# A change to a kernel

A Trainium2 kernel in raw Bass. Each change is traced through the code before it is run; then its result is given, and at the end why.

## The inputs

From the reference program:

~~~python
kernel_name = 'mk_sandwich_d1_jaxref_r8_c51f67'
~~~

The reference program's inputs, by name, type and shape:

~~~text
L0_attn_hidden_states: float32 [1, 1024, 256]
L0_attn_q_a_w: float32 [192, 256]
L0_attn_q_a_ln_w: float32 [192]
L0_attn_q_b_w: float32 [3072, 192]
L0_attn_kv_a_w: float32 [1088, 256]
L0_attn_kv_a_ln_w: float32 [64]
L0_attn_kv_b_w: float32 [4096, 64]
L0_attn_o_w: float32 [256, 2048]
L0_attn_sp_q_w: float32 [256, 256]
L0_attn_sp_k_w: float32 [256, 256]
L0_attn_sp_v_w: float32 [256, 256]
L0_attn_sp_o_w: float32 [256, 256]
L0_attn_gate_w: float32 [2, 256]
L0_attn_gate_b: float32 [2]
L0_ffn_up_kernel: float32 [256, 1024]
L0_ffn_up_bias: float32 [1024]
L0_ffn_down_kernel: float32 [1024, 256]
L0_ffn_down_bias: float32 [256]
~~~

## The kernel

This version passes the check below. Parts that the changes do not touch are left out, as marked.

~~~python
from contextlib import ExitStack
import numpy as np
import concourse.bass as bass
from concourse import mybir
F32 = mybir.dt.float32
F32R = mybir.dt.float32r
I32 = mybir.dt.int32
ALU = mybir.AluOpType
ACT = mybir.ActivationFunctionType
AX = mybir.AxisListType.X
P = 128
S, HID = 1024, 256
H, NOPE, ROPE, DV = 16, 128, 64, 128
DQ = NOPE + ROPE
QR, LAT = 192, 64
PH, PD = 16, 16
# ... lines 17 to 19 left out
NP = H // 2
HALF = 512
# ... lines 22 to 24 left out
NW = 12
def prologue(nc, a, d, g):
# ... lines 27 to 40 left out
    with ExitStack() as ctx:
        def sb(name, shape, dt=F32):
            return ctx.enter_context(nc.sbuf_tensor(name, shape, dt))
        def sem(name):
            return ctx.enter_context(nc.semaphore(name))
        bank = [ctx.enter_context(nc.psum_tensor(f"a_bank{i}", [P, HALF], F32)) for i in range(8)]
# ... lines 47 to 71 left out
        ident, cpair, gates, xT, wst = g["ident"], g["cpair"], g["gates"], g["ctx67"], g["wst"]
# ... lines 73 to 103 left out
        def half_of(i):
            return slice(i * HALF, (i + 1) * HALF)
# ... lines 106 to 111 left out
        def _(sp):
# ... lines 113 to 124 left out
            for h in range(2):
                rows = heads[NOPE:DQ].rearrange("d (n two) r -> d n two r", two=2)[:, :, h, :]
                at = slice(64 * h, 64 * h + 64)
                sp.dma_start(wpe[at, :, 0:QR], rows).then_inc(s_wpe, 16)
                sp.dma_start(wpe[at, :, QR:256], rows[:, :, P:QR]).then_inc(s_wpe, 16)
            sp.dma_start(lnq[:, :], a["q_a_ln_w"].rearrange("(a n) -> a n", a=1).broadcast_to((P, QR))).then_inc(s_ln, 16)
            sp.dma_start(lnkv[:, :], a["kv_a_ln_w"].rearrange("(a n) -> a n", a=1).broadcast_to((P, LAT))).then_inc(s_ln, 16)
            sp.dma_start(gate_b[:, :], a["gate_b"].rearrange("(a n) -> a n", a=1).broadcast_to((P, 2))).then_inc(s_ln, 16)
# ... lines 133 to 135 left out
            sp.dma_start(g["cos"][:, :], a["rope"][0]).then_inc(s_const, 16)
            sp.dma_start(g["sin"][:, :], a["rope"][1]).then_inc(s_const, 16)
            for job in jobs:
                if job[0] == "spqk":
                    w, h = job[1:]
                    evacuated(sp, index[job])
                    for lo, t in enumerate(sp_stage(job)):
                        sp.dma_start(d["spqk"][w, lo, 0:P, half_of(h)], t.bitcast(F32)).then_inc(sp_stored, 16)
# ... lines 144 to 153 left out
        def _(pool):
            own = [0]
            def link(ins):
                own[0] += 1
                ins.then_inc(pool_own, 1)
                pool.wait_ge(pool_own, own[0])
# ... lines 160 to 176 left out
            pool.tensor_tensor(g["xl"][:, :, :], xT[:, :, :], g["xh"][:, :, :].bitcast(F32), ALU.subtract).then_inc(xl_ready, 1)
# ... lines 178 to 267 left out
        def _(act):
            for n, job in enumerate(jobs):
# ... lines 270 to 282 left out
                if job == ("spqk", 0, 0):
                    act.activation(g["xh"][:, :, :], xT[:, :, :], ACT.Copy).then_inc(xh_ready, 1)
# ... lines 285 to 291 left out
        def _(dve):
            own = [0]
            def link(ins):
                own[0] += 1
                ins.then_inc(dve_own, 1)
                dve.wait_ge(dve_own, own[0])
# ... lines 298 to 305 left out
            for q in range(2):
                dve.wait_ge(rstd_ready, q + 1)
                for t in range(4 * q, 4 * q + 4):
                    dve.tensor_scalar(xn[:, t, :], xn[:, t, :], mv[:, t, 0:1], rstd[:, t:t + 1],
                                      ALU.subtract, ALU.mult).then_inc(xn_ready, 1)
            def normalise(q):
# ... lines 312 to 318 left out
                for t in range(4 * q, 4 * q + 4):
                    ins = dve.scalar_tensor_tensor(m1[:, t, 0:QR], m1[:, t, 0:QR], rms[:, 0, t:t + 1],
# ... lines 321 to 324 left out
            for n, job in enumerate(jobs):
                kind = job[0]
                if kind in split:
                    his[0] += 1
                    dve.wait_ge(hi_ready, his[0])
                    src, hi = bank[n % 8], hi_of(job)
# ... lines 331 to 333 left out
                    else:
                        lo = (sp_stage(job)[1] if kind == "spqk" else
                              g["kyl" if kind == "cT" else "qm0l"][:, half_of(job[1])])
                        dve.tensor_tensor(lo, src[:, :], hi.bitcast(F32), ALU.subtract).then_inc(ev_dve, 1)
# ... lines 338 to 340 left out
                if kind == "proj1" and job[1] % 4 == 3:
# ... lines 342 to 348 left out
                    if q:
                        dve.wait_ge(s_ln, 48)
                        link(dve.tensor_tensor(gl[:, :, :], m1[:, :, 256:258],
                                               gate_b[:, :].unsqueeze(1).broadcast_to((P, NT, 2)), ALU.add))
                        link(dve.tensor_reduce(gmax[:, :], gl[:, :, :], AX, ALU.max))
                        dve.tensor_tensor(gl[:, :, :], gl[:, :, :], gmax[:, :].unsqueeze(2).broadcast_to((P, NT, 2)),
# ... lines 355 to 358 left out
                if job == ("lat1", 0):
                    dve.wait_ge(w0_hi, 1)
                    link(dve.tensor_tensor(wst[:, 0, 6:12, :].rearrange("p c j -> p (c j)"),
                                           wall[:, 0, :, :].rearrange("p c j -> p (c j)"),
                                           wst[:, 0, 0:6, :].rearrange("p c j -> p (c j)").bitcast(F32), ALU.subtract))
            dve.wait_ge(gexp, 1)
            link(dve.tensor_reduce(gsum[:, :], gl[:, :, :], AX, ALU.add))
            link(dve.reciprocal(gsum[:, :], gsum[:, :]))
            link(dve.tensor_tensor(gates[:, :, :], gl[:, :, :], gsum[:, :].unsqueeze(2).broadcast_to((P, NT, 2)),
                                   ALU.mult))
def pattern_weights(g):
    flat = [g["kxl_f"][:, 1, 0:HALF], g["kxl_f"][:, 1, HALF:S], g["kxh_f"][:, 1, 0:HALF]]
    return [t.rearrange("p (k n) -> p k n", n=HID) for t in flat]
ORDER = [0, 2, 3, 1]
UNIT_STEP = {0: 0, 2: 1, 3: 3, 1: 5}
# ... lines 374 to 379 stand in the diff
    [("sk", 0), ("sv", 0)],
    [("sk", 1), ("pm", 0)],
    [("pm", 1), ("P", 3), ("pm", 2)],
    [("pm", 3), ("pm", 4), ("sk", 2)],
    [("pm", 5), ("P", 1), ("pm", 6)],
    [("pm", 7), ("oT", 0), ("pm", 8), ("oT", 1)],
# ... lines 386 to 394 left out
BY_ACT = ("mT", "pT", "S", "oT", "vo", "o", "sv")
def unit_at(v, p):
    steps = UNIT_STEP if v else UNIT_FIRST
    return {at: u for u, at in steps.items()}.get(p) if v < NP else None
def x_steps(v):
# ... lines 400 to 402 left out
    for s in range(16):
        step = []
        if v <= NP:
            step.append(("T", s))
        if v < NP:
            step += [("pm", pm + i) for i in range(min(PM_STEP[s], 1))]
        if v <= NP:
            step.append(("M", s))
# ... lines 411 to 433 left out
def attention(nc, a, d, g):
# ... lines 435 to 439 left out
        for step in xs[v]:
# ... lines 441 to 443 left out
    with ExitStack() as ctx:
        def sb(name, shape, dt=F32):
            return ctx.enter_context(nc.sbuf_tensor(name, shape, dt))
        def sem(name):
            return ctx.enter_context(nc.semaphore(name))
        NX = 3
        xb = [ctx.enter_context(nc.psum_tensor(f"xb{i}", [P, 2, HALF], F32)) for i in range(NX)]
        pvm = ctx.enter_context(nc.psum_tensor("pvm", [P, HALF], F32))
        pvp = ctx.enter_context(nc.psum_tensor("pvp", [P, HALF], F32))
        kxh, kxl, kyh, kyl = g["kxh"], g["kxl"], g["kyh"], g["kyl"]
        qxh, qxl, qyh, qyl = g["qxh"], g["qxl"], g["qyh"], g["qyl"]
        wst = g["wst"]
        raw, rot, rc = g["raw"], g["rot"], g["rc"]
        em = g["em"]
        ep = sb("ep", [P, 8, HALF])
        acc = sb("acc", [P, 2, HALF])
        pq = sb("pq", [P, 2, 2, HALF], F32R)
        with nc.sbuf_tensor("pk_f", [P, 2, 2, S], F32) as pk_f:
            pass
        pk = sb("pk", [P, 2, 2, S], F32R)
# ... lines 464 to 466 left out
        mr = sb("mr", [P, S], F32R)
        mrp = sb("mrp", [4, HALF], F32R)
        m2 = sb("m2", [P, 2, 4, 2, 2])
        ms = sb("ms", [P, 2, 4, 65])
        m2p = sb("m2p", [P, 4, 4, 2])
        msp = sb("msp", [P, 4, 4])
        ctxr = sb("ctxr", [P, HALF])
# ... lines 474 to 481 stand in the diff
        SK = [(0, 0, (1,)), (0, 1, (0, 1)), (1, 1, (0, 1))]
        sk_out = [(g["qxh"][:, 1, HALF:S], g["qxl"][:, 1, HALF:S]), (g["qyh"][:, 1, :], g["qyl"][:, 1, :]),
                  (g["qxh"][:, 1, :], g["qxl"][:, 1, :])]
        vf = pk_f[:, 1, :, :].rearrange("p a b -> p (a b)")
        o_nat = em[:, :, :].rearrange("p a b -> p (a b)").rearrange("p (m n) -> p m n", m=2)
        oT = ep[:, :, :].rearrange("p a b -> p (a b)").rearrange("p (h n) -> p h n", n=HID)
# ... lines 488 to 495 stand in the diff
        vstored = sem("vstored")
        w_hi = sem("w_hi")
        w_lo = sem("w_lo")
        cleared = sem("cleared")
        zeroed = sem("zeroed")
        sel_set = sem("sel_set")
# ... lines 502 to 512 left out
        turned = [sem(f"turned{i}") for i in range(2)]
        sin_done = sem("sin_done")
        roped = sem("roped")
        rope_hi = sem("rope_hi")
        rope_lo = sem("rope_lo")
        mm_ready = sem("mm_ready")
        pm_ready = sem("pm_ready")
        mrow_in = sem("mrow_in")
        wraw_in = sem("wraw_in")
# ... lines 522 to 545 stand in the diff
        def x_wait(eng, v, tile):
            eng.wait_ge(x_ready, x_index[(v, *tile)] + 1)
        def x_emptied(eng, v, tile):
            if tile[0] in ("T", "M"):
                eng.wait_ge(ep_ready if tile[0] == "T" else em_ready, NS * (v - 1) + tile[1] + 1)
                return
            kind = tile[0] in BY_ACT
            n = sum(t[1] not in ("T", "M") and (t[1] in BY_ACT) == kind and i <= x_index[(v, *tile)]
                    for t, i in x_index.items())
            eng.wait_ge(x_act if kind else x_dve, n)
        def adds(it, q, kt):
            return 14 * it + 7 * q + max(kt, 1)
        def order_of(v, u):
            return 4 * v + ORDER.index(u)
        def half_of(i):
            return slice(i * HALF, (i + 1) * HALF)
# ... lines 562 to 564 left out
        def _(sp):
            def load_stacks(v):
                quad, b = v // 2, v % 2
                for w, cols in ((0, half_of(v % 2)), (1, slice(0, S))):
                    to = pk if w else pq
                    for j in range(2):
                        for slot in range(3):
                            lo = int(slot == (2 if w == 0 else 1))
                            src = d["spqk"][w, lo, 64 * quad:64 * quad + 64, cols].rearrange(
                                "(t j p) n -> j p t n", j=2, p=PD)[j]
                            at = 64 * j + PD * slot
                            sp.dma_start(to[at:at + PD, b, :, :].bitcast(F32), src).then_inc(stack_in[b], 16)
            def load_vp(v):
                to = vp[:, v % 2, :, :, :].rearrange("p t n e -> p (t n) e")
                sp.dma_start(to[:, :, 0:PD], d["vp"][v // 2].rearrange("p (g e) -> p g e", e=PD)).then_inc(vp_in[v % 2], 16)
            def load_weights(v):
                if v > 1:
                    sp.wait_ge(w_lo, v - 1)
                sp.dma_start(wraw[:, :, :].rearrange("p c j -> p (c j)"), d["wst"][v]).then_inc(wraw_in, 16)
            def load_minus_one(b):
                sp.wait_ge(sel_set, 3)
                for j in range(2):
                    row = 64 * j + 3 * PD
# ... lines 588 to 590 left out
            def store_pattern(i):
                w, m, halves = SK[i]
                x_emptied(sp, 0, ("sk", i))
                for lo, t in enumerate(sk_out[i]):
                    sp.dma_start(d["spqk"][w, lo, m * P:(m + 1) * P, halves[0] * HALF:(halves[-1] + 1) * HALF],
                                 t.bitcast(F32)).then_inc(sk_stored[i], 16)
            def first_slot():
                load_stacks(0)
                turn(0, ORDER[0])
                turn(0, ORDER[1])
# ... lines 601 to 604 left out
                for m in range(2):
                    sp.dma_start(spo_nat[m][:, :, 0:PD], a["sp_o_w"][m * P:(m + 1) * P, :].rearrange(
                        "p (g e) -> p g e", e=PD)).then_inc(spo_in, 16)
# ... lines 608 to 611 left out
                turn(0, ORDER[2])
                store_pattern(2)
                turn(0, ORDER[3])
                x_emptied(sp, 0, ("sv", 1))
                for q in range(4):
                    sp.dma_start(d["vp"][q].rearrange("p (t n) -> p t n", t=NT),
                                 vf.rearrange("p (t n) -> p t n", n=HID)[:, :, 64 * q:64 * q + 64]).then_inc(vstored, 16)
# ... lines 619 to 621 left out
            def turn(v, u):
                n = order_of(v, u)
                sp.wait_ge(raw_ready, n + 1)
                if n >= 2:
                    sp.wait_ge(roped, n - 1)
# ... lines 627 to 639 stand in the diff
                sp.wait_ge(pat_stored, 16 * PDIRECT)
# ... lines 641 to 654 stand in the diff
                    if v >= 2:
                        x_wait(sp, v - 1, ("T", NS - 1))
                    else:
                        for s in sk_stored:
                            sp.wait_ge(s, 32)
# ... lines 660 to 700 stand in the diff
            pool.memset(sums[:, :], 0.0).then_inc(cleared, 1)
            pool.memset(vp[:, :, :, :, PD:32], 1.0).then_inc(cleared, 1)
            pool.memset(ones[:, :], 1.0).then_inc(cleared, 1)
            pool.memset(ms[:, :, :, :], 0.0).then_inc(zeroed, 1)
            pool.memset(mr[:, :].bitcast(F32), 0.0).then_inc(zeroed, 1)
# ... lines 706 to 710 left out
            def rope(v, u):
                n = order_of(v, u)
                pool.wait_ge(turned[n % 2], 64 * (n // 2 + 1))
                pool.tensor_tensor(rot[:, n % 2, :], rot[:, n % 2, :], g["sin"][:, half_of(u % 2)],
                                   ALU.mult).then_inc(sin_done, 1)
# ... lines 716 to 718 left out
                else:
                    x_emptied(pool, v, ("P", u))
                pool.tensor_tensor(rc[:, n % 2, :], rc[:, n % 2, :], rot[:, n % 2, :], ALU.add).then_inc(roped, 1)
            def rope_lo_of(v, u):
                n = order_of(v, u)
                hi, lo = (qxh, qxl) if u < 2 else (kxh, kxl)
                half = half_of(u % 2)
                pool.wait_ge(rope_hi, n + 1)
                pool.tensor_tensor(lo[:, v % 2, half], rc[:, n % 2, :], hi[:, v % 2, half].bitcast(F32),
                                   ALU.subtract).then_inc(rope_lo, 1)
            def add(it, s):
# ... lines 730 to 734 left out
                if kt == 1:
                    if q == 1:
                        x_wait(pool, it + 1, ("S", 0))
                    elif it >= 1:
                        x_wait(pool, it + 1, ("S", 1))
                    else:
                        x_wait(pool, 0, ("vo", 3))
# ... lines 742 to 757 left out
        def _(act):
            def produce(v, u):
                tile, n = x_bank(v, ("P", u)), order_of(v, u)
                if n >= 2:
                    act.wait_ge(turned[n % 2], 64 * (n // 2))
# ... lines 763 to 766 left out
                if u < 2:
                    act.activation(qyh[:, v % 2, half_of(u)], tile[:, 1, :], ACT.Copy).then_inc(lat_hi, 1)
            def x_tile(v, tile):
# ... lines 770 to 772 left out
                x_wait(act, v, tile)
                src = x_bank(v, tile)
                if kind == "P":
                    produce(v, i)
                elif kind == "sk":
# ... lines 778 to 780 left out
                    act.activation(hi.rearrange("p (h n) -> p h n", h=n), src[:, 0:n, :], ACT.Copy).then_inc(sk_hi, 1)
# ... lines 782 to 784 left out
                elif kind == "T":
# ... lines 786 to 789 left out
                    act.activation(ep[:, j:j + 2, :], src[:, :, :], ACT.Exp, scale=PAT_SCALE).then_inc(ep_ready, 1)
                elif kind == "M":
# ... lines 792 to 797 left out
                    act.activation(em[:, j:j + 2, :], src[:, :, :], ACT.Exp, scale=MAIN_SCALE).then_inc(em_ready, 1)
                elif kind == "mT":
                    if (v, i) == (0, 0):
                        act.wait_ge(zeroed, 2)
                    act.activation(mr[0:65, half_of(i)], src[0:65, 0, :], ACT.Copy).then_inc(x_act, 1)
                elif kind == "pT":
                    if v:
                        act.wait_ge(mrow_in, 64 * v)
                    act.activation(mrp[:, :], src[0:4, 0, :], ACT.Copy).then_inc(x_act, 1)
                elif kind == "oT":
                    to = oT[:, 2 * i:2 * i + 2, :] if i < 8 else g["spoT"][:, 2 * (i - 8):2 * (i - 8) + 2, :]
                    act.activation(to.rearrange("p h n -> p (h n)"), src[:, 0, :], ACT.Copy).then_inc(x_act, 1)
                elif kind == "o":
# ... lines 811 to 813 left out
                    act.activation(em[:, i, :], src[:, 0, :], ACT.Copy).then_inc(x_act, 1)
                elif kind == "vo":
                    act.activation(vo_out[i][:, :], src[:, 0, :], ACT.Copy).then_inc(x_act, 1)
                elif kind == "S":
                    n = 2 * (v - 2) + 1 if i else 2 * (v - 1)
                    if n:
                        act.wait_ge(ctx_ready, n)
                    act.activation(sums[:, :], src[:, 0, :], ACT.Copy).then_inc(x_act, 1)
            def rope_hi_of(v, u):
                n = order_of(v, u)
                act.wait_ge(roped, n + 1)
                to = (qxh if u < 2 else kxh)[:, v % 2, half_of(u % 2)]
                act.activation(to, rc[:, n % 2, :], ACT.Copy).then_inc(rope_hi, 1)
            for v in slots:
                it = v - 1
                for s in range(NS):
                    if s == 1 and v >= 2 or s == 9 and 1 <= v <= NP:
                        n = 2 * (v - 2) + 1 if s == 1 else 2 * it
                        act.wait_ge(pvm_done, NT * (n + 1))
                        if n:
                            act.wait_ge(ctx_ready, n)
                            act.wait_ge(ctx_stored, 16 * min(n, DIRECT))
                        else:
                            act.wait_ge(vo_stored, 64)
                        act.activation(ctxr[:, :], pvm[:, :], ACT.Copy).then_inc(ctx_out, 1)
                    if s == 2 and v >= 2:
                        act.wait_ge(pvp_done, NT * (v - 1))
                        if v > 2:
                            act.wait_ge(pat_ready, v - 2)
                        act.activation(pvr[:, :], pvp[:, :], ACT.Copy).then_inc(pat_out, 1)
# ... lines 844 to 852 left out
        def _(dve):
            def produce(v, u):
                tile, n = x_bank(v, ("P", u)), order_of(v, u)
                half = half_of(u % 2)
# ... lines 857 to 859 left out
                if u < 2:
                    dve.tensor_tensor(rc[:, n % 2, :], tile[:, 0, :], g["cos"][:, half], ALU.mult).then_inc(cos_done, 1)
                    dve.wait_ge(lat_hi, 2 * v + u + 1)
                    dve.tensor_tensor(qyl[:, v % 2, half], tile[:, 1, :], qyh[:, v % 2, half].bitcast(F32),
                                      ALU.subtract).then_inc(x_dve, 1)
                else:
                    dve.tensor_tensor(rc[:, n % 2, :], tile[:, 0, :], g["cos"][:, half], ALU.mult).then_inc(x_dve, 1)
            def x_tile(v, tile):
# ... lines 868 to 877 left out
                x_wait(dve, v, tile)
                src = x_bank(v, tile)
                if kind == "pm":
                    t, tp, kt = i // 4, i // 2 % 2, i % 2
                    dve.tensor_reduce(m2p[:, t, 2 * tp:2 * tp + 2, kt], src[:, :, :], AX, ALU.max).then_inc(x_dve, 1)
                    if i == 15:
                        x_emptied(dve, v, tile)
                        if v:
                            x_wait(dve, v - 1, ("pT", 0))
                        dve.tensor_reduce(msp[:, :, :], m2p[:, :, :, :], AX, ALU.max).then_inc(pm_ready, 1)
                else:
                    q, t, kt = i // 8, i // 2 % 4, i % 2
                    dve.tensor_reduce(m2[:, q, t, :, kt], src[:, :, :], AX, ALU.max).then_inc(x_dve, 1)
                    if i % 8 == 7:
                        x_emptied(dve, v, tile)
# ... lines 893 to 996 stand in the diff
                    if weights_at(v, s):
                        dve.wait_ge(w_hi, v + 1)
                        dve.tensor_tensor(wst[:, (v + 1) % 2, 6:12, :].rearrange("p c j -> p (c j)"),
# ... lines 1000 to 1008 stand in the diff
                for n, (w, x) in enumerate(pairs):
                    mm = pe.matmul(out, w, x, start=(n == 0), stop=(n == len(pairs) - 1))
                return mm
            def paired(out, pairs, rows):
                for n, (w, x) in enumerate(pairs):
                    for h in range(2):
                        at = slice(64 * h, 64 * h + rows)
                        mm = pe.matmul(out[:, h, :], w[at, :], x[at, :], start=(n == 0), stop=(n == len(pairs) - 1))
                return mm
            def main_scores(it, s, out):
                q, kt, b = s // NT, s % NT, it % 2
                keys, queries = slice(kt * P, (kt + 1) * P), half_of(q)
                xkh, xkl, ykh, ykl = kxh[:, b, keys], kxl[:, b, keys], kyh[:, keys], kyl[:, keys]
                xqh, xql, yqh, yql = (t[:, b, queries] for t in (qxh, qxl, qyh, qyl))
                if s == 0:
                    pe.wait_ge(rope_lo, 4 * (it + 1))
                    x_emptied(pe, it, ("P", LAST))
                if s % NT == 0:
                    x_emptied(pe, it + q, ("mT", q))
# ... lines 1028 to 1032 left out
            def pattern_scores(it, s, out):
# ... lines 1034 to 1038 left out
                return paired(out, [(pk[:, b, tp, kt * P:(kt + 1) * P], pq[:, b, tp, :])], 3 * PD + 1)
            def main_values(it, s):
                q, kt = s // NT, s % NT
                if kt == 0 and (it or q):
                    pe.wait_ge(ctx_out, 2 * it + q)
# ... lines 1044 to 1048 left out
            def pattern_values(it, kt):
                if kt == 0:
                    pe.wait_ge(vp_in[it % 2], 16 * (it // 2 + 1))
                    if it:
                        pe.wait_ge(pat_out, it)
# ... lines 1054 to 1058 left out
            def x_tile(v, tile):
# ... lines 1060 to 1068 left out
                elif kind == "P":
# ... lines 1070 to 1072 left out
                    half = half_of(i % 2)
                    if i < 2:
                        qm0h, qm0l, qm1 = g["qm0h"][:, half], g["qm0l"][:, half], g["qm1"][:, half]
# ... lines 1076 to 1079 left out
                    else:
                        pairs = []
                        for k in range(NK):
                            xh, xl = g["xh"][:, k, half], g["xl"][:, k, half]
                            pairs += [(hi[4 + k], xh), (lo[4 + k], xh), (hi[4 + k], xl)]
                        mm = passes(out[:, 0, :], pairs)
                elif kind == "pm":
# ... lines 1087 to 1089 left out
                    mm = paired(out, [(pq[:, b, tp, t * P:(t + 1) * P], pk[:, b, tp, half_of(kt)])], 3 * PD)
                elif kind == "mm":
# ... lines 1092 to 1097 left out
                    queries, keys = slice(at, at + P), half_of(kt)
                    mm = paired(out, [(qxh[:, pair % 2, queries], kxh[:, pair % 2, keys]),
                                      (qyh[:, pair % 2, queries], kyh[:, keys])], 64)
                elif kind == "sk":
                    w, m, halves = SK[i]
                    for j, h in enumerate(halves):
                        mm = passes(out[:, j, :], [(spT[w][:, k, m * P:(m + 1) * P], xT[:, k, half_of(h)])
                                                   for k in range(NK)])
                elif kind == "sv":
                    for j in range(4):
                        t = 4 * i + j
                        mm = passes(out[:, j // 2, j % 2 * HID:(j % 2 + 1) * HID],
                                    [(xT[:, k, t * P:(t + 1) * P], spT[2][:, k, :]) for k in range(NK)])
                elif kind == "oT":
# ... lines 1112 to 1114 left out
                    for j in range(4):
                        r, m = 2 * i + j // 2, j % 2
                        if i < 8:
                            src = o_nat[:, m, r * DV:(r + 1) * DV]
                        else:
                            src = spo_nat[m][:, 4 * (r - 16):4 * (r - 15), :].rearrange("p h e -> p (h e)")
# ... lines 1121 to 1127 stand in the diff
                elif kind == "vo":
                    x_emptied(pe, 0, ("oT", 9))
                    for j in range(2):
                        for h in range(2):
                            hd = 2 * (2 * i + j) + h
                            mm = pe.matmul(out[64 * h:64 * h + 64, 0, j * HID:(j + 1) * HID], wv[:, hd, :],
# ... lines 1134 to 1142 left out
                elif kind == "S":
# ... lines 1144 to 1166 left out
def context_tile(g, pair):
    if pair >= 6:
        return g["ctx67"][:, pair - 6, :]
    return g[PAIRED[pair]][:, 0, :].bitcast(F32)
def pattern_tile(g, n):
    if n < NP - 2:
        return g["wst"][:, n // 3, 4 * (n % 3):4 * (n % 3) + 4, :].rearrange("p c j -> p (c j)").bitcast(F32)
    return g["raw"][:, n - (NP - 2), :]
def output_projection(pe, g, out, t):
    half, tq = divmod(t, 4)
# ... lines 1177 to 1183 left out
def epilogue(nc, a, d, g, out):
# ... lines 1185 to 1192 left out
    with ExitStack() as ctx:
        def sb(name, shape, dt=F32):
            return ctx.enter_context(nc.sbuf_tensor(name, shape, dt))
        def sem(name):
            return ctx.enter_context(nc.semaphore(name))
        bank = [ctx.enter_context(nc.psum_tensor(f"c_bank{i}", [P, HALF], F32)) for i in range(8)]
# ... lines 1199 to 1222 left out
        own = sem("c_own")
# ... lines 1224 to 1273 left out
        def _(pe):
# ... lines 1275 to 1278 left out
            for n, job in enumerate(jobs):
# ... lines 1280 to 1288 left out
                elif kind == "up":
                    q, m = job[1:]
                    half = slice(q * HALF, (q + 1) * HALF)
# ... lines 1292 to 1308 left out
        def _(act):
            ups = 0
            act.wait_ge(bias_in, 32)
            for n, job in enumerate(jobs):
# ... lines 1313 to 1316 left out
                if kind == "xT":
                    k, q = job[1:]
                    act.activation(x2h[:, k, q * HALF:(q + 1) * HALF], o[:, :], ACT.Copy).then_inc(x2_hi, 1)
# ... lines 1320 to 1333 left out
        def _(dve):
            count = [0]
            def link(ins):
                count[0] += 1
                ins.then_inc(own, 1)
                dve.wait_ge(own, count[0])
# ... lines 1340 to 1354 left out
            def mix(tiles):
                for stage in range(2):
                    for t in tiles:
# ... lines 1358 to 1364 left out
                        ins = dve.scalar_tensor_tensor(ya[:, t % 4, :], o[:, 0:HID], gates[:, t, 0:1], ya[:, t % 4, :],
# ... lines 1366 to 1388 left out
            def final_norm(q, stage):
# ... lines 1390 to 1394 left out
                elif stage == 1:
                    normalise(2, q, tiles(yf, 0), srcs).then_inc(ev_dve, 1)
                    evacuated(dve, index[("yT", 2 * q)])
                    dve.engine_nop().then_inc(ev_dve, 1)
# ... lines 1399 to 1402 left out
            def lo_of_input(q):
                for k in range(NK):
                    n = index[("xT", k, q)]
                    half = slice(q * HALF, (q + 1) * HALF)
# ... lines 1407 to 1435 left out
NAMES = {
# ... lines 1437 to 1440 left out
    "gate_w": "L0_attn_gate_w", "gate_b": "L0_attn_gate_b", "ffn_up": "L0_ffn_up_kernel",
    "up_bias": "L0_ffn_up_bias", "ffn_down": "L0_ffn_down_kernel", "down_bias": "L0_ffn_down_bias",
}
def build(nc, a, out):
    def scratch(name, shape, dt=F32):
        return nc.dram_tensor(name, shape, dt, kind="Internal").ap()
    d = {
        "wst": scratch("wst_d", (NP, P, 6 * P)),
        "spqk": scratch("spqk_d", (2, 2, HID, S)),
        "vp": scratch("vp_d", (4, P, NT * 64)),
# ... lines 1451 to 1456 stand in the diff
            return ctx.enter_context(nc.sbuf_tensor(name, shape, dt))
        g = {"ident": sb("ident", [P, P]), "gates": sb("gates", [P, NT, 2]), "mhalf": sb("mhalf", [P, 2 * NT])}
        with ExitStack() as inner:
            def sbi(name, shape, dt=F32):
                return inner.enter_context(nc.sbuf_tensor(name, shape, dt))
            def two_types(shapes):
                with ExitStack() as before:
# ... lines 1464 to 1478 stand in the diff
                "em": sbi("em", [P, 8, HALF]), "spoT": sbi("spoT", [P, 4, HID]),
            }
            attention(nc, a, d, g)
            epilogue(nc, a, d, g, out)
def constants():
    consts = np.zeros((P, P + 256), np.float32)
# ... lines 1485 to 1490 left out
    angle = np.outer(inv_freq, np.arange(S, dtype=f32)).astype(f32)
    c, s = np.cos(angle), np.sin(angle)
    rope = np.stack([np.concatenate([c] * 4), np.concatenate([-s, s] * 2)]).astype(f32)
    return consts, rope
def kernel(**inputs):
# ... lines 1496 to 1507 left out
    out = nc.dram_tensor("out_0", (1, S, HID), F32, kind="ExternalOutput").ap()
# ... lines 1509 to 1511 left out
~~~

## The check

Each version is built for the chip and then run in the instruction-level simulator with its race detector on. The run must end, and the outputs must be finite and agree with the reference within bounds. A version can fail by a data race, a semaphore race, a deadlock, NaN or inf, wrong values, a read of memory that it has not written, or a refusal by the build. The simulator fills memory that was never written with NaN and refuses most reads of bytes that still belong to an earlier tile.

## Change 1, to the kernel above

~~~diff
--- before.py
+++ after.py
@@ -374,6 +374,7 @@
 UNIT_FIRST = {0: 0, 2: 1, 3: 4, 1: 6}
 PM_STEP = [0, 0, 1, 1, 2, 1, 2, 2, 2, 2, 1, 1, 1, 0, 0, 0]
 MM_LATE = 9
+Q_STEP = [1, 1, 3, 1, 1, 1, 1, 0, 0, 0, 1, 1, 1, 2, 3, 3]
 FIRST = [
     [("P", 0)],
     [("P", 2)],
@@ -474,8 +475,10 @@
         sums = sb("sums", [P, HALF])
         pvr = sb("pvr", [P, HALF])
         prec = sb("prec", [P, HALF])
-        amax = sb("amax", [P, 32])
-        inv = sb("inv", [P, 32])
+        rs = sb("rs", [P, 2 * HALF // P])
+        prs = sb("prs", [P, 4 * HALF // P])
+        amax = sb("amax", [P, HALF // 32])
+        inv = sb("inv", [P, HALF // 32])
         wraw = sb("wraw", [P, 6, P])
         ident, cpair, xT = g["ident"], g["cpair"], g["ctx67"]
         spT = pattern_weights(g)
@@ -488,8 +491,8 @@
         wv = acc[:, :, :].rearrange("p a b -> p (a b)").rearrange("p (h l) -> p h l", l=LAT)
         spo_nat = [t[:, :].rearrange("p (g e) -> p g e", e=32) for t in (ctxr, sums)]
         vo_out = [ctxr, sums, pvr, prec]
-        natural = [g["cos"], g["sin"]]
-        code, absolute, sign = (g[n + "_f"][:, :] for n in ("qm0h", "qm0l", "qm1"))
+        natural, sign, absolute, code = (g["work_f"][:, i // 2, i % 2 * HALF:(i % 2 + 1) * HALF] for i in range(4))
+        quantized = g["work"][:, 1, HALF:S]
         neg_in = [sem(f"neg_in{i}") for i in range(2)]
         sk_hi = sem("sk_hi")
         sk_stored = [sem(f"sk_stored{i}") for i in range(3)]
@@ -522,24 +525,32 @@
         stack_in = [sem(f"stack_in{i}") for i in range(2)]
         vp_in = [sem(f"vp_in{i}") for i in range(2)]
         ctx_out = sem("ctx_out")
-        rec_part = sem("rec_part")
+        sum_in = sem("sum_in")
+        rec_done = sem("rec_done")
+        rec_stored = sem("rec_stored")
+        rec_in = sem("rec_in")
         ctx_ready = sem("ctx_ready")
         ctx_stored = sem("ctx_stored")
         pat_out = sem("pat_out")
-        pat_part = sem("pat_part")
+        psum_in = sem("psum_in")
+        prec_done = sem("prec_done")
+        prec_stored = sem("prec_stored")
+        prec_in = sem("prec_in")
         pat_ready = sem("pat_ready")
         pat_stored = sem("pat_stored")
         ow_in = sem("ow_in")
         spo_in = sem("spo_in")
         vo_stored = sem("vo_stored")
-        ffn_in = [sem(f"ffn_in{i}") for i in range(2)]
-        transposed = sem("transposed")
+        nat_in = sem("nat_in")
+        ffn_stored = sem("ffn_stored")
         q_own = sem("q_own")
         ctx_back = sem("ctx_back")
         block = ctx.enter_context(nc.Block())
-        DIRECT = 2 * NP - 4
+        DIRECT = 2 * NP - 2
         PDIRECT = NP - 2
         NSTACK = 12
+        QUANTIZE = 20
+        NBACK = 4 + PDIRECT + DIRECT + 8
         LAST = ORDER[3]
         def x_bank(v, tile):
             return xb[x_index[(v, *tile)] % NX]
@@ -627,13 +638,53 @@
                 for b in range(4):
                     o = b ^ 1
                     sp.dma_start(rot[32 * b:32 * b + 32, n % 2, :], raw[32 * o:32 * o + 32, n % 2, :]).then_inc(turned[n % 2], 16)
+            def load_natural(c):
+                k, half = c // 2, half_of(c % 2)
+                if c:
+                    sp.wait_ge(q_own, QUANTIZE * (c - 1) + 1)
+                if k < 2:
+                    sp.dma_start(natural, a["ffn_up"][k * P:(k + 1) * P, half]).then_inc(nat_in, 16)
+                else:
+                    rows = a["ffn_down"].rearrange("(k p) n -> p k n", p=P)[:, 2 * (c - 4):2 * (c - 3), :]
+                    sp.dma_start(natural.rearrange("p (k n) -> p k n", n=HID), rows).then_inc(nat_in, 16)
+            def store_ffn(c):
+                sp.wait_ge(q_own, QUANTIZE * (c + 1))
+                sp.dma_start(d["ffn"][c], code).then_inc(ffn_stored, 16)
             def load_ffn(c):
-                src = (a["ffn_up"][c * P:(c + 1) * P, :] if c < 2 else
-                       a["ffn_down"].rearrange("(k p) n -> p k n", p=P)[:, 4 * (c - 2):4 * (c - 1), :])
-                to = natural[c % 2][:, :]
-                if c >= 2:
-                    to = to.rearrange("p (k n) -> p k n", n=HID)
-                sp.dma_start(to, src).then_inc(ffn_in[c % 2], 16)
+                to = g["xh" if c < 4 else "xl"][:, c // 2 % 2, half_of(c % 2)]
+                sp.wait_ge(ffn_stored, 16 * (c + 1))
+                sp.dma_start(to.bitcast(F32), d["ffn"][c]).then_inc(ctx_back, 16)
+            def gather(n):
+                v, i = n // 2 + 1 + n % 2, n % 2
+                x_emptied(sp, v, ("S", i))
+                for h in range(2):
+                    sp.dma_start(rs[64 * h:64 * h + 64, :], sums[64 * h:64 * h + 1, :].rearrange(
+                        "o (p c) -> o p c", p=64)).then_inc(sum_in, 16)
+            def spread(n):
+                sp.wait_ge(rec_done, n + 1)
+                sp.dma_start(d["rec"][n].rearrange("h (p c) -> (h p) c", p=64), rs[:, :]).then_inc(rec_stored, 16)
+                sp.wait_ge(rec_stored, 16 * (n + 1))
+                for h in range(2):
+                    sp.dma_start(sums[64 * h:64 * h + 64, :], d["rec"][n, h:h + 1, :].broadcast_to((64, HALF))
+                                 ).then_inc(rec_in, 16)
+            def gather_pattern(it):
+                sp.wait_ge(pat_out, it + 1)
+                for hh in range(4):
+                    row = 32 * hh + PD
+                    sp.dma_start(prs[32 * hh:32 * hh + 32, :], pvr[row:row + 1, :].rearrange(
+                        "o (p c) -> o p c", p=32)).then_inc(psum_in, 16)
+            def spread_pattern(it):
+                sp.wait_ge(prec_done, it + 1)
+                sp.dma_start(d["prec"][it].rearrange("h (p c) -> (h p) c", p=32), prs[:, :]).then_inc(prec_stored, 16)
+                if it:
+                    sp.wait_ge(pat_ready, it)
+                    sp.wait_ge(pat_stored, 16 * min(it, PDIRECT))
+                else:
+                    sp.wait_ge(vo_stored, 64)
+                sp.wait_ge(prec_stored, 16 * (it + 1))
+                for hh in range(4):
+                    sp.dma_start(prec[32 * hh:32 * hh + 32, :], d["prec"][it, hh:hh + 1, :].broadcast_to((32, HALF))
+                                 ).then_inc(prec_in, 16)
             def load_epilogue():
                 for j in range(4):
                     sp.dma_start((rot if j < 2 else rc)[:, j % 2, :], d["vo"][j]).then_inc(ctx_back, 16)
@@ -641,14 +692,19 @@
                 for n in range(PDIRECT):
                     sp.dma_start(pattern_tile(g, n), d["pat"][n]).then_inc(ctx_back, 16)
                 x_wait(sp, NP - 1, ("M", NS - 1))
-                sp.wait_ge(ctx_stored, 16 * DIRECT)
-                for n in range(DIRECT):
+                sp.wait_ge(ctx_stored, 16 * (DIRECT - 2))
+                for n in range(DIRECT - 2):
                     half = half_of(n % 2)
                     sp.dma_start(context_tile(g, n // 2)[:, half], d["ctx"][n // 2, :, half]).then_inc(ctx_back, 16)
-                for c in (2, 3):
-                    sp.wait_ge(transposed, c - 1)
+                for c in range(7):
                     load_ffn(c)
-                sp.wait_ge(ctx_back, 16 * (4 + PDIRECT + DIRECT))
+            def load_last():
+                store_ffn(7)
+                sp.wait_ge(ctx_stored, 16 * DIRECT)
+                for n in range(DIRECT - 2, DIRECT):
+                    half = half_of(n % 2)
+                    sp.dma_start(context_tile(g, n // 2)[:, half], d["ctx"][n // 2, :, half]).then_inc(ctx_back, 16)
+                load_ffn(7)
             first_slot()
             for v in slots:
                 if 1 <= v < NP:
@@ -660,41 +716,57 @@
                     load_stacks(v)
                     if v + 1 < NP:
                         load_weights(v + 1)
+                if 1 <= v <= NP:
+                    load_natural(v - 1)
+                if 1 <= v < NP:
                     turn(v, ORDER[0])
                     turn(v, ORDER[1])
                     if v >= 2:
                         sp.wait_ge(pvp_done, NT * (v - 1))
                     load_vp(v)
+                if 2 <= v <= NP:
+                    store_ffn(v - 2)
                 if 3 <= v <= NP:
                     sp.wait_ge(pat_ready, v - 2)
                     sp.dma_start(d["pat"][v - 3], prec[:, :]).then_inc(pat_stored, 16)
+                if v >= 2:
+                    gather(2 * (v - 2) + 1)
+                    gather_pattern(v - 2)
+                if 1 <= v < NP:
+                    turn(v, ORDER[2])
+                if v >= 2:
+                    spread(2 * (v - 2) + 1)
+                    spread_pattern(v - 2)
+                if 1 <= v < NP:
+                    turn(v, ORDER[3])
                 if v == NP:
                     load_epilogue()
-                if 1 <= v < NP:
-                    for u in ORDER[2:]:
-                        turn(v, u)
-                if 2 <= v < NP:
+                if 2 <= v <= NP:
                     sp.wait_ge(ctx_ready, 2 * (v - 2) + 2)
                     sp.dma_start(d["ctx"][v - 2, :, HALF:S], ctxr[:, :]).then_inc(ctx_stored, 16)
                 if v == NP - 1:
                     sp.wait_ge(rope_lo, 4 * NP)
                     sp.wait_ge(sin_done, 4 * NP)
                     x_emptied(sp, NP - 1, ("P", LAST))
-                    load_ffn(0)
-                    load_ffn(1)
+                if 1 <= v <= NP:
+                    gather(2 * (v - 1))
+                    spread(2 * (v - 1))
+                if v == NP:
+                    load_last()
                 if v < NP:
                     x_emptied(sp, v, ("pT", 0))
                     for hh in range(4):
                         at = 64 * (hh % 2) + 3 * PD
                         sp.dma_start(pq[at:at + 1, v % 2, hh // 2, :].bitcast(F32),
                                      mrp[hh:hh + 1, :].bitcast(F32)).then_inc(mrow_in, 16)
-                if 1 <= v < NP - 1:
+                if 1 <= v < NP:
                     sp.wait_ge(ctx_ready, 2 * (v - 1) + 1)
                     sp.dma_start(d["ctx"][v - 1, :, 0:HALF], ctxr[:, :]).then_inc(ctx_stored, 16)
                 if v == 0:
                     for j in range(4):
                         x_emptied(sp, 0, ("vo", j))
                         sp.dma_start(d["vo"][j], vo_out[j][:, :]).then_inc(vo_stored, 16)
+            sp.wait_ge(ctx_back, 16 * NBACK)
         @block.gpsimd
         def _(pool):
             pool.memset(ctxr[:, :], 0.0).then_inc(cleared, 1)
@@ -893,104 +965,93 @@
                         if q == 0 and v == 0:
                             dve.wait_ge(zeroed, 2)
                         dve.tensor_reduce(ms[:, q, :, 0:65:64], m2[:, q, :, :, :], AX, ALU.max).then_inc(mm_ready, 1)
-            QUARTER = HALF // 4
-            def main_reciprocal(v, i, j):
-                n = 2 * (v - 2) + 1 if i else 2 * (v - 1)
-                cols = slice(j * QUARTER, (j + 1) * QUARTER)
-                if j == 0:
-                    x_emptied(dve, v, ("S", i))
-                dve.reciprocal(sums[:, cols], sums[:, cols]).then_inc(rec_part, 1)
-                if j == 3:
-                    dve.wait_ge(rec_part, 4 * (n + 1))
-                    dve.wait_ge(ctx_out, n + 1)
-                    to = ctxr[:, :]
-                    if n >= DIRECT:
-                        to = context_tile(g, n // 2)[:, half_of(n % 2)]
-                    dve.tensor_tensor(to, ctxr[:, :], sums[:, :], ALU.mult).then_inc(ctx_ready, 1)
-            def pattern_reciprocal(it, j):
-                cols = slice(j * QUARTER, (j + 1) * QUARTER)
-                if j == 0:
-                    dve.wait_ge(pat_out, it + 1)
-                    if it:
-                        dve.wait_ge(pat_ready, it)
-                        dve.wait_ge(pat_stored, 16 * min(it, PDIRECT))
-                    else:
-                        dve.wait_ge(vo_stored, 64)
-                    if it == PDIRECT:
-                        for t in turned:
-                            dve.wait_ge(t, 128 * NP)
-                    dve.stream_shuffle(prec[:, :], pvr[:, :], [i | 16 for i in range(32)]).then_inc(pat_part, 1)
-                    dve.wait_ge(pat_part, 5 * it + 1)
-                dve.reciprocal(prec[:, cols], prec[:, cols]).then_inc(pat_part, 1)
-                if j == 3:
-                    dve.wait_ge(pat_part, 5 * it + 5)
-                    to = prec[:, :] if it < PDIRECT else pattern_tile(g, it)
-                    dve.tensor_tensor(to, pvr[:, :], prec[:, :], ALU.mult).then_inc(pat_ready, 1)
+            def main_reciprocal(n):
+                dve.wait_ge(sum_in, 32 * (n + 1))
+                dve.reciprocal(rs[:, :], rs[:, :]).then_inc(rec_done, 1)
+            def main_division(n):
+                dve.wait_ge(rec_in, 32 * (n + 1))
+                dve.wait_ge(ctx_out, n + 1)
+                to = ctxr[:, :]
+                if n >= DIRECT:
+                    to = context_tile(g, n // 2)[:, half_of(n % 2)]
+                    dve.wait_ge(q_own, 8 * QUANTIZE)
+                    dve.wait_ge(ffn_stored, 16 * 8)
+                dve.tensor_tensor(to, ctxr[:, :], sums[:, :], ALU.mult).then_inc(ctx_ready, 1)
+            def pattern_reciprocal(it):
+                dve.wait_ge(psum_in, 64 * (it + 1))
+                dve.reciprocal(prs[:, :], prs[:, :]).then_inc(prec_done, 1)
+            def pattern_division(it):
+                dve.wait_ge(prec_in, 64 * (it + 1))
+                to = prec[:, :]
+                if it >= PDIRECT:
+                    to = pattern_tile(g, it)
+                    for t in turned:
+                        dve.wait_ge(t, 128 * NP)
+                dve.tensor_tensor(to, pvr[:, :], prec[:, :], ALU.mult).then_inc(pat_ready, 1)
             def between(v, s):
                 if v >= 2:
-                    for j in {2: (0, 1), 3: (2,), 4: (3,)}.get(s, ()):
-                        main_reciprocal(v, 1, j)
-                if 1 <= v <= NP and 10 <= s < 14:
-                    main_reciprocal(v, 0, s - 10)
-                late = {13: (0,), 14: (1, 2), 15: (3,)} if v <= NP else {5: (0, 1, 2, 3)}
-                if v >= 2:
-                    for j in late.get(s, ()):
-                        pattern_reciprocal(v - 2, j)
-            own = [0]
+                    if s == 3:
+                        main_reciprocal(2 * (v - 2) + 1)
+                        pattern_reciprocal(v - 2)
+                    if s == 6:
+                        main_division(2 * (v - 2) + 1)
+                    if s == 7:
+                        pattern_division(v - 2)
+                if 1 <= v <= NP:
+                    if s == 11:
+                        main_reciprocal(2 * (v - 1))
+                    if s == 14:
+                        main_division(2 * (v - 1))
+            links = [0]
             def link(ins):
-                own[0] += 1
+                links[0] += 1
                 ins.then_inc(q_own, 1)
-                dve.wait_ge(q_own, own[0])
-            QUANTIZE = 18
+            def linked():
+                if links[0]:
+                    dve.wait_ge(q_own, links[0])
             def quantize(c, step):
-                spread = lambda t: t[:, :].unsqueeze(2).broadcast_to((P, 32, 32))
+                spread = lambda t: t[:, :].unsqueeze(2).broadcast_to((P, HALF // 32, 32))
                 blocks = lambda t: t.rearrange("p (b j) -> p b j", j=32)
-                thresholds = {6: 3.5, 7: 2.5, 9: 1.75, 10: 1.25, 11: 0.75, 12: 0.25}
+                thresholds = {8: 3.5, 9: 2.5, 11: 1.75, 12: 1.25, 13: 0.75, 14: 0.25}
+                linked()
                 if step == 0:
-                    if c == 0:
-                        x_wait(dve, NP - 1, ("P", LAST))
-                    dve.wait_ge(ffn_in[c % 2], 16 * (c // 2 + 1))
-                    link(dve.transpose(sign, natural[c % 2][:, :]))
-                    dve.engine_nop().then_inc(transposed, 1)
+                    dve.wait_ge(nat_in, 16 * (c + 1))
+                    link(dve.transpose(sign, natural))
                 elif step == 1:
                     link(dve.tensor_reduce(amax[:, :], blocks(sign), AX, ALU.max, apply_absolute_value=True))
                 elif step == 2:
                     link(dve.tensor_scalar(amax[:, :], amax[:, :], 1e-30, None, ALU.max))
+                elif step == 3:
                     link(dve.tensor_scalar(amax[:, :].bitcast(I32), amax[:, :].bitcast(I32), 0x7F800000, None,
                                            ALU.bitwise_and))
+                elif step == 4:
                     link(dve.reciprocal(inv[:, :], amax[:, :]))
-                elif step == 3:
+                elif step == 5:
                     link(dve.tensor_scalar(absolute.bitcast(I32), sign.bitcast(I32), 0x7FFFFFFF, None, ALU.bitwise_and))
-                elif step == 4:
+                elif step == 6:
                     link(dve.scalar_tensor_tensor(blocks(absolute), blocks(absolute), 4.0, spread(inv), ALU.mult,
                                                   ALU.mult))
-                elif step == 5:
+                elif step == 7:
+                    if c:
+                        dve.wait_ge(ffn_stored, 16 * c)
                     link(dve.tensor_scalar(code, absolute, 5.0, 2.0, ALU.is_ge, ALU.mult))
                 elif step in thresholds:
                     link(dve.scalar_tensor_tensor(code, absolute, thresholds[step], code, ALU.is_ge, ALU.add))
-                elif step == 8:
+                elif step == 10:
                     link(dve.tensor_scalar(code, code, 2.0, None, ALU.mult))
-                elif step == 13:
+                elif step == 15:
                     link(dve.tensor_scalar(sign.bitcast(I32), sign.bitcast(I32), -2147483648, None, ALU.bitwise_and))
-                elif step == 14:
+                elif step == 16:
                     link(dve.tensor_tensor(code.bitcast(I32), code.bitcast(I32), sign.bitcast(I32), ALU.bitwise_or))
-                elif step == 15:
+                elif step == 17:
                     link(dve.scalar_tensor_tensor(blocks(code), blocks(code), 0.125, spread(amax), ALU.mult, ALU.mult))
-                elif step == 16:
+                elif step == 18:
                     link(dve.transpose(absolute, code))
-                elif step == 17:
-                    to = g["xh"][:, c, :] if c < 2 else g["xl"][:, c - 2, :]
-                    link(dve.tensor_copy(to, absolute))
-            def quantized(v, s):
-                if v < NP - 1 or (v, s) < (NP - 1, 9):
-                    return 0
-                if v == NP - 1:
-                    return 1
-                return (3 if s < 7 else 4) if v == NP else 6
-            q_step = 0
+                elif step == 19:
+                    link(dve.tensor_copy(quantized, absolute))
             for v in slots:
+                q_step = 0
                 for s in range(NS):
-                    q_end = min(q_step + quantized(v, s), 4 * QUANTIZE)
                     for tile in xs[v][s]:
                         x_tile(v, tile)
                     between(v, s)
@@ -1000,9 +1061,11 @@
                                           wraw[:, :, :].rearrange("p c j -> p (c j)"),
                                           wst[:, (v + 1) % 2, 0:6, :].rearrange("p c j -> p (c j)").bitcast(F32),
                                           ALU.subtract).then_inc(w_lo, 1)
-                    while q_step < q_end:
-                        quantize(*divmod(q_step, QUANTIZE))
-                        q_step += 1
+                    if 1 <= v <= NP:
+                        q_end = min(q_step + (Q_STEP[s] if v < NP else 3), QUANTIZE)
+                        for step in range(q_step, q_end):
+                            quantize(v - 1, step)
+                        q_step = q_end
         @block.tensor
         def _(pe):
             def passes(out, pairs):
@@ -1121,7 +1184,7 @@
                         mm = pe.transpose(out[:, 0, j * P:(j + 1) * P], src, ident[:, :])
                 elif kind == "o":
                     if i == 0:
-                        pe.wait_ge(ctx_back, 16 * (4 + PDIRECT + DIRECT))
+                        pe.wait_ge(ctx_back, 16 * NBACK)
                         pe.wait_ge(ctx_ready, 2 * NP - 1)
                         pe.wait_ge(pat_ready, NP - 1)
                     mm = output_projection(pe, g, out[:, 0, :], i)
@@ -1451,6 +1514,9 @@
         "ctx": scratch("ctx_d", (NP, P, S)),
         "pat": scratch("pat_d", (NP, P, HALF)),
         "vo": scratch("vo_d", (4, P, HALF)),
+        "ffn": scratch("ffn_d", (8, P, HALF)),
+        "rec": scratch("rec_d", (2 * NP, 2, HALF)),
+        "prec": scratch("prec_d", (NP, 4, HALF)),
     }
     with ExitStack() as ctx:
         def sb(name, shape, dt=F32):
@@ -1464,15 +1530,16 @@
                     plain = {n + "_f": before.enter_context(nc.sbuf_tensor(n + "_f", shape, F32))
                              for n, shape in shapes.items()}
                 return plain | {n: sbi(n, shape, F32R) for n, shape in shapes.items()}
-            g |= two_types({"qm0h": [P, S], "qm0l": [P, S], "qm1": [P, S]})
             g |= {
+                "qm0h": sbi("qm0h", [P, S], F32R), "qm0l": sbi("qm0l", [P, S], F32R), "qm1": sbi("qm1", [P, S], F32R),
                 "cos": sbi("cos", [P, S]), "sin": sbi("sin", [P, S]),
                 "cpair": sbi("cpair", [P, NT, 2, LAT]),
                 "xh": sbi("xh", [P, NK, S], F32R), "xl": sbi("xl", [P, NK, S], F32R),
                 "kyh": sbi("kyh", [P, S], F32R), "kyl": sbi("kyl", [P, S], F32R),
             }
             g |= two_types({n: [P, 2, S] for n in PAIRED})
-            g |= {"ctx67": sbi("ctx67", [P, 2, S]), "wst": sbi("wst", [P, 2, NW, P], F32R)}
+            g |= two_types({"work": [P, 2, S]})
+            g |= {"ctx67": g["work_f"], "wst": sbi("wst", [P, 2, NW, P], F32R)}
             prologue(nc, a, d, g)
             g |= {
                 "raw": sbi("raw", [P, 2, HALF]), "rot": sbi("rot", [P, 2, HALF]), "rc": sbi("rc", [P, 2, HALF]),
~~~

### Trace

1. The hunks in order.
   - `Q_STEP` is a new 16-entry list.
   - `rs` is [128,8] and `prs` is [128,16]. `amax` and `inv` shrink from 32 to 16 columns.
   - `natural`, `sign`, `absolute` and `code` become four [128,512] quarters of `g["work_f"]`. `quantized` is the F32R view of the last quarter.
   - New semaphores cover sums, reciprocals, natural loads and ffn stores. `DIRECT` goes from 12 to 14, `QUANTIZE` from 18 to 20, and `NBACK` is new.
   - SP gains `load_natural`, `store_ffn`, `gather`, `spread`, their pattern forms and `load_last`, and its slot order changes.
   - DVE loses the four-part reciprocals and the shuffle. It gets compact reciprocals and divisions, and one quantize chunk per slot.
   - PE waits for `NBACK`.
   - DRAM gains `ffn`, `rec` and `prec`. `work` replaces `ctx67` and carries two names.

2. Space. `rs` adds 32 B and `prs` adds 64 B, while `amax` and `inv` drop 64 B each. The net is -32 B per partition. `work` is the size of the old `ctx67`, and its `_f` twin is released before it is allocated, as for `PAIRED`. No growth.

3. Does anything still read xT when `natural` is loaded? xT is `work_f`, and PE reads it in the `sk` and `sv` tiles of slot 0. `load_natural(0)` runs in SP's slot 1. Before it, `store_pattern(2)` waits for `sk` 2 and `x_emptied(sp, 0, ("sv", 1))` waits for `sv` 1. Both are consumed after their matmuls, so the DMA is ordered. DVE writes `sign` only after `nat_in`. Closed by those two waits.

4. Quantize count. Steps 0 to 19 each make exactly one `link`: thresholds are 8, 9, 11, 12, 13, 14, and 10 doubles. That is 20, equal to `QUANTIZE`. `Q_STEP` sums 1+1+3+1+1+1+1+0+0+0+1+1+1+2+3+3 = 20. In slot 8, three per s end at s=6. Chunk c finishes at q_own = 20(c+1), which `store_ffn` waits for. `linked()` waits for the preceding link before each operation, which the Trainium skill's VectorE page requires for same-engine read-after-write.
   Values: code sums 2·(2+1+1)+4 = 12 at the top, twice the largest level 6. The scales 4.0 and 0.125 are unchanged.

5. Reuse of the four quarters. `load_natural(c)` waits for `QUANTIZE * (c - 1) + 1`, which is the transpose of chunk c-1 and the last reader of `natural`. Step 7, the first to write `code` for chunk c, waits for `ffn_stored` at 16c. For c=1 (slot 2), SP issues that store after two turns and `pvp_done` 8. DVE reaches step 7 at s=5 (running total 1,2,5,6,7,8). Units 0 and 2 come at steps 0 and 1, and ACT wants the same `pvp_done` at s=2, so no printed dependency returns to DVE s=5. Closed.

6. Shapes of the chunks. For c=0..3, rows are k=0,1 with two halves, going to `xh[:, c//2, half]`. For c=4, k 0:2 of ffn_down go to `xl[:,0,0:512]`, and for c=7, k 6:8 go to `xl[:,1,512:]`. That matches the old layout. Blocks are 16 by 32 in 512 columns, matching `amax`. The transpose works in 32x32 blocks, so halving the width changes nothing.

7. The main denominator. For n=1, `gather` gives v = 0+1+1 = 2 and i=1; for n=14, v=8 and i=0. It sends row 64h as [1,64,8] into `rs` [64,8]: 512 elements on each side, source partition from dim 0, later steps inside the row. Could the differing rank be refused? The Trainium skill's SBUF and DMA rules are kept, and it does not say more about matching ranks. This stays as a small doubt.
   DRAM `rec[n]` as (h p) c has strides 512 and 8, and 64·8 = 512, so it merges to [128,8]. The broadcast restores 64 equal rows per head.

8. Its ordering. `sum_in` reaches 32(n+1), then `rec_done`, then store, then `rec_stored` 16(n+1), then two broadcasts, then `rec_in` 32(n+1). The store-to-load through DRAM has its full completion wait, as the skill's DMA page demands. Can gather n+1 add to `sum_in` early? It follows the ACT copy, which waits for ctx_ready n+1, so division n is past. `rs` is rewritten only after SP waited on `rec_stored`. No mixed increments.

9. The pattern denominator. The old shuffle took row i|16; rows 16..31 come from vp columns set to ones. The new source row `32 * hh + PD` is row 16 of each group. Counts: four DMAs give 64 for `psum_in` and `prec_in`. `prec` is overwritten only after `pat_ready` it and `pat_stored` min(it,6); it=0 waits `vo_stored` 64, since `prec` held `vo_out[3]`. At v=9, it=7 needs 96, supplied by v=3..8. Closed.

10. A cycle on SP or DVE? In slot v (2..7) SP does turn 0, turn 2, `load_vp`, `store_ffn`, gather, `gather_pattern`, turn 3, spread, `spread_pattern`, turn 1. DVE reaches its reciprocals at s=3 and divisions at s=6 and s=7. Turn 3 needs `raw_ready` from unit 3 at step 3 and `roped` for unit 0. Neither needs a division. Turn 1 (unit at step 5) follows `spread_pattern`, whose `prec_done` comes at s=3. Even n uses reciprocal s=11 and division s=14; the old first part sat at s=10, so S 0 is consumed by then. The mrow DMA now follows `spread`, which waits on nothing from `pT`. No cycle is found.

11. The `ctx_stored` wait of 16·12 in `load_epilogue`. Thirteen stores have been issued by then (0..12, since `1 <= v < NP` now stores n=12). Could n=12 partial increments satisfy 192 in place of an older store? ACT waits for `ctx_stored` 16·12 before writing ctxr for n=12, and store 12 waits for `ctx_ready` 13 after that. So 192 was already complete when store 12 was issued. Closed.

12. Slot 8. `load_epilogue` reads ffn 0..6, with `ffn_stored` at most 112 and store 6 already issued. xh and xl were released by `x_emptied(sp, NP - 1, ("P", LAST))`. SP then stores n=13, which ACT's n=14 copy needs (224). Then come gather and spread 14, and `load_last`: it waits q_own 160, so natural and sign are free for n=12 and 13, which land in `ctx67[:,0,:]`. DVE division 14 writes `absolute` and division 15 writes `code`, both after q_own 160 and `ffn_stored` 128. SP issues store 7 without waiting for division 14, so this does not lock.

13. `ctx_back`: 4 + 6 + 12 + 7 + 2 + 1 = 32, and `NBACK` = 4+6+14+8 = 32. PE waits for all of them, and SP issues them without waiting on PE's `o` tiles. The final SP wait covers the block end.

14. Names and types. The F32R `tensor_copy` writes `quantized`, and `code` stores those bytes through the F32 name, ordered by q_own. Loads into xh and xl use `bitcast(F32)`, like the stacks. The `_f` names of qm0h, qm0l and qm1 are gone; the left-out prologue lines could use them, but no printed line does.

15. Weighing. No certain fault was found. The riskiest new access is the context data placed over the quantizer's work area. It is closed by `dve.wait_ge(ffn_stored, 16 * 8)` and by the q_own wait in `store_ffn(7)`. The residue is the rank difference in the gathers and unseen lines. A pass is forecast.

Verdict before the run: it passes the check (chance of passing: 80 in 100).

### Result

The version read memory that it had not written, or went out of bounds.

~~~text
RuntimeError: Attempt to read data for sbuf tensor work_f (id: 31) accessed memory that's potentially conflicting with
  - work (line 1527, 
~~~

## Trying a fix

The message names a read through `work_f` of bytes that conflict with `work`. Its number 1527 is the allocation line inside `sbi` and belongs to `work`; the message is cut after it. `code` is quarter 3 of `work_f`, columns 512 to 1023 of row 1. `quantized` is the same bytes under `work`. Step 19 of chunk 0 writes `quantized`, q_own reaches 20, and `store_ffn(0)` then issues `sp.dma_start(d["ffn"][c], code)`, a read under the old name. q_own orders the events but does not change which tensor owns the bytes. The added store line sets it off. A repair must read the result under the name that wrote it. Patching the store keeps the F32R copy. In the next chunk, step 7 rewrites `code` in full before step 8 reads it, and no other printed line reads those bytes between steps 19 and 7.

~~~diff
--- before.py
+++ after.py
@@ -650,5 +650,5 @@
             def store_ffn(c):
                 sp.wait_ge(q_own, QUANTIZE * (c + 1))
-                sp.dma_start(d["ffn"][c], code).then_inc(ffn_stored, 16)
+                sp.dma_start(d["ffn"][c], quantized.bitcast(F32)).then_inc(ffn_stored, 16)
             def load_ffn(c):
                 to = g["xh" if c < 4 else "xl"][:, c // 2 % 2, half_of(c % 2)]
~~~

The store now reads the tensor that step 19 wrote, and `bitcast(F32)` matches the DRAM dtype, as in the `spqk` stores. Address, size and every count stay the same: 20 links per chunk, 16 per store, 32 transfers in `NBACK`. The later context data is written and read through `work_f`. The remaining risk is a fault in slots 2 to 9 that the early stop hid, such as a race around the gathers or the last quarters; none was found in the printed waits. Chance of passing: 82 in 100.

The patched version passed the check.

The run confirms the cause: with the store reading under the writer's name, the refusal is gone and no second fault shows. The patch moves the same bytes under the same wait, so it only quiets the check. No overlap and no part of the change is given up. The other place to mend is step 19's destination: writing it as `code` would also match the names, but would give up the F32R write. The patched version was not run on a chip.

## Why change 1 failed

The rule is the check's own: most reads of bytes that still belong to another tensor, this store's among them, are refused, even where a semaphore orders them after the write. By the code, a chip would read the same address after the same q_own wait and would not be harmed.

Before the change the quantizer never read its final copy through an alias: its last step wrote `g["xh"]` or `g["xl"]` directly.

The trace in hindsight. Step 14 went wrong. It held the pair, "`code` stores those bytes through the F32 name, ordered by q_own", and closed it on order alone, as if a semaphore settled ownership too. The printed code shows the care taken elsewhere: `store_pattern` stores `sk_out`, F32R data, as `t.bitcast(F32)`. Setting step 19's destination name beside the source name in `store_ffn` would have shown the fault.

Step 2 noted the twin allocation for space only. Step 5, which ordered the stores of `code`, and step 15 passed over the alias. Step 15 ranked the context data over the work area as riskiest, but `context_tile` for pairs 6 and 7 goes through `ctx67`, which is `work_f`, and is covered by its waits.

The doubt in step 7 about the gather's [1,64,8] source against a [64,8] destination did no harm: the patched version keeps those lines and passes. The counts in steps 4, 12 and 13 (20, 160, 32) hold.

To carry over. When a change gives one SBUF region two tensor names for two dtypes, pair each read with the last write of those bytes and check that both use the same name, with `bitcast` for the type; a correct semaphore wait does not answer this.
